# A change to a kernel

A Trainium2 kernel in Tile for eight cores. Each change is traced through the code before it is run; then its result is given, and at the end why.

## The inputs

From the reference program:

~~~python
kernel_name = 'mk_seq_postln_d2_jaxref_r8_db498f'
~~~

The reference program's inputs, by name, type and shape, before any split over the cores:

~~~text
L0_attn_x: bfloat16 [1, 1024, 256]
L0_attn_Wqkv: bfloat16 [256, 768]
L0_attn_bqkv: bfloat16 [768]
L0_attn_Wo: bfloat16 [256, 256]
L0_attn_bo: bfloat16 [256]
L0_ffn_w_gate: bfloat16 [256, 1024]
L0_ffn_w_up: bfloat16 [256, 1024]
L0_ffn_w_down: bfloat16 [1024, 256]
L1_attn_in_proj_w: bfloat16 [1024, 256]
L1_attn_conv_w: bfloat16 [512, 4]
L1_attn_conv_b: bfloat16 [512]
L1_attn_x_proj_w: bfloat16 [48, 512]
L1_attn_dt_proj_w: bfloat16 [512, 16]
L1_attn_dt_proj_b: bfloat16 [512]
L1_attn_A_log: bfloat16 [512, 16]
L1_attn_D: bfloat16 [512]
L1_attn_out_proj_w: bfloat16 [256, 512]
L1_ffn_gate_w: bfloat16 [16, 256]
L1_ffn_w_gate_up: bfloat16 [16, 256, 352]
L1_ffn_w_down: bfloat16 [16, 176, 256]
L1_ffn_shared_gate_up: bfloat16 [256, 704]
L1_ffn_shared_down: bfloat16 [352, 256]
~~~

## The kernel

This version passes the check below. Parts that the changes do not touch are left out, as marked.

~~~python
import numpy as np
import concourse.bass as bass
from concourse import mybir
AF = mybir.ActivationFunctionType
ALU = mybir.AluOpType
BF = mybir.dt.bfloat16
F16 = mybir.dt.float16
F32 = mybir.dt.float32
I32 = mybir.dt.int32
GROUPS = [list(range(8))]
EPS = 1e-5
STEPS = [[0], [1], [2], [3], [4, 5], [6, 7]]
def input_shard_spec():
    return {"L1_attn_A_log": (("core_a", "core_b", "hbm"), None)}
def _tables():
    import ml_dtypes
    bf = ml_dtypes.bfloat16
    p = np.arange(128)
    mk = np.zeros((8, 128, 128), np.float32)
    for r in range(8):
        k = np.maximum(0, -((-(p - r)) // 8))
        for q in range(4):
# ... lines 23 to 27 left out
    ident = np.eye(128, dtype=np.float32)
    sel = np.zeros((128, 8, 8, 16), np.float32)
# ... lines 30 to 34 left out
    for base in (0, 32):
        for n in range(16):
            selbc[base + n, :, n] = 1.0
    sely = np.zeros((128, 4, 32), np.float32)
# ... lines 39 to 42 left out
    big = np.concatenate(
        [ident, mr.reshape(128, 32), sel.reshape(128, 1024), selbc.reshape(128, 128)], axis=1
    )
    return mk.astype(bf), big.astype(bf), np.concatenate([ident, sely.reshape(128, 128)], 1).astype(np.float32)
def hi_view(ap2d):
    return ap2d.bitcast(BF).rearrange("p (n two) -> p n two", two=2)[:, :, 1]
def kernel(tc, ins, outs):
    nc = tc.nc
    V, S, G, T = nc.vector, nc.scalar, nc.gpsimd, nc.tensor
# ... lines 52 to 59 left out
    ) as pp:
        def ps(shape=(128, 512), dt=F32):
            return pp.tile(list(shape), dt, name="ps", tag="ps")
        def pacc(shape=(128, 4, 128), dt=F32):
            return pp.tile(list(shape), dt, name="pacc", tag="pacc", bufs=3)
        def sb(shape, dt, name):
            return wp.tile(list(shape), dt, name=name)
        acm = tc.sbuf_pool(name="attn", bufs=1)
        ap_ = acm.__enter__()
        def sa(shape, dt, name):
            return ap_.tile(list(shape), dt, name=name)
# ... lines 71 to 73 left out
        big = sb([128, 128 + 32 + 1024 + 128], BF, "big")
# ... lines 75 to 111 left out
        wd = sb([128, 2, 4, 256], BF, "wd")
        dma(out=wd[:], in_=ins["L0_ffn_w_down"].rearrange("(f p j) m -> p f j m", f=2, j=4))
        dma(out=big[:, 160:1312], in_=big_d[:, 160:1312])
        win = sb([128, 8, 256], BF, "win")
# ... lines 116 to 121 left out
        wout = sb([128, 2, 512], BF, "wout")
        dma(out=wout[:], in_=ins["L1_attn_out_proj_w"].rearrange("(k p) d -> p k d", p=128))
        xpw = sb([48, 512], BF, "xpw")
# ... lines 125 to 127 left out
        egu = sb([128, 2, 16, 352], BF, "egu")
        def load_egu(k):
            dma(out=egu[:, k], in_=ins["L1_ffn_w_gate_up"].rearrange("e (k p) n -> k p e n", p=128)[k])
        dtw = sb([128, 4, 16], BF, "dtw")
# ... lines 132 to 134 left out
        dtT = sb([81, 4, 128], BF, "dtT")
# ... lines 136 to 140 left out
        cwb = sb([128, 4, 4], BF, "cwb")
        cbb = sb([128, 2, 4], BF, "cbb")
# ... lines 143 to 151 left out
        alog = sb([128, 8], BF, "alog")
        dma(out=alog[:], in_=ins["L1_attn_A_log"].rearrange("(g j) n -> (j n) g", g=8))
        edn = sb([128, 22, 256], BF, "edn")
        dma(out=edn[:], in_=ins["L1_ffn_w_down"].rearrange("e i m -> (e i) m").rearrange("(k p) m -> p k m", p=128))
        gw = sb([16, 256], BF, "gw")
        dma(out=gw[:], in_=ins["L1_ffn_gate_w"][:, :])
        sdn = sb([128, 3, 256], BF, "sdn")
        dma(out=sdn[:, 0:2, :], in_=ins["L1_ffn_shared_down"][0:256].rearrange("(k p) n -> p k n", p=128))
        dma(out=sdn[0:96, 2, :], in_=ins["L1_ffn_shared_down"][256:352])
        ident = big[:, 0:128]
        mr = big[:, 128:160]
        sel = big[:, 160:1184].rearrange("p (g m) -> p g m", g=8)
        selbc = big[:, 1184:1312]
        identf = idf[:, 0:128]
        sely = idf[:, 128:256].rearrange("p (g m) -> p g m", g=4)
        ident16 = sb([128, 128], F16, "ident16")
        V.tensor_copy(ident16[:], ident)
        ones = sb([128, 512], BF, "ones")
# ... lines 170 to 174 left out
        mhalf = sb([128, 1], F32, "mhalf")
        G.memset(mhalf[:], -0.5)
        def layernorm(y, name):
            st = rp.tile([128, 6], F32, name=name + "st", tag="lnst")
            mv = rp.tile([128, 2], F32, name=name + "mv", tag="lnmv")
            ve = rp.tile([128, 1], F32, name=name + "ve", tag="lnve")
            rs = rp.tile([128, 1], F32, name=name + "rs", tag="lnrs")
            V.bn_stats(st[:], y)
            V.bn_aggr(mv[:], st[:])
            V.tensor_scalar(ve[:], mv[:, 1:2], EPS, None, ALU.add)
            G.tensor_tensor(rs[:], ve[:], mhalf[:], ALU.pow)
            return mv, rs
        def transpose_split(xn, dst_hi, dst_lo, pst):
            for k in range(2):
                T.transpose(pst[:, k, :], xn[:, 128 * k : 128 * k + 128], identf)
            S.activation(dst_hi, pst[:], AF.Copy)
            V.tensor_tensor(dst_lo, pst[:], dst_hi, ALU.subtract)
        PE_ONLY = {mybir.EngineType.PE}
# ... lines 193 to 201 left out
        vv = sa([128, 8, 16, 32], BF, "vv")
        def warm(n):
            p = ps()
            for _ in range(n):
                for q in range(4):
                    T.matmul(p[32 * q : 32 * q + 32, :], ones[:, 0:32], ones[:], start=True, stop=True)
        def keep(t_, start=False):
            for q in range(4):
                T.matmul(
                    t_[32 * q : 32 * q + 32, :], zq[:], ones[:], start=start, stop=True, skip_group_check=True
                )
        def xtrans(h):
            pt = pacc((128, 2, 4, 128), BF)
            for b in range(4):
                for k in range(2):
                    T.transpose(pt[:, k, b, :], xall[:, 4 * h + b, 128 * k : 128 * k + 128], ident)
            for k in range(2):
                (V.tensor_copy if k == 0 else S.copy)(
                    xT[:, k, 512 * h : 512 * h + 512], pt[:, k].rearrange("p b s -> p (b s)")
                )
        def qtrans():
            pt = pacc((128, 2, 128), BF)
            for k in range(2):
                T.transpose(pt[:, k, :], xown[:, 128 * k : 128 * k + 128], ident)
            V.tensor_copy(xoT[:], pt[:])
        def qproj():
            pq = pacc((128, 2, 2, 128))
            for c in range(2):
# ... lines 230 to 238 left out
            V.tensor_tensor(ql[:], pq[:], qh[:], ALU.subtract)
        def kproj(c, h):
            p = ps()
            for k in range(2):
# ... lines 243 to 253 left out
            )
        def vproj(b2):
            p = ps((128, 2, 256))
            for b in range(2):
                kb = 2 * b2 + b
                for k in range(2):
                    T.matmul(
                        p[:, b, :], xT[:, k, 128 * kb : 128 * kb + 128], wqkv[:, k, 512:768], start=(k == 0), stop=(k == 1)
                    )
            dst = vv[:, 2 * b2 : 2 * b2 + 2]
            pv = p[:].rearrange("p b (h d) -> p b h d", d=16)
            S.copy(dst[:, :, :, 0:16], pv)
            V.tensor_tensor(dst[:, :, :, 16:32], pv, dst[:, :, :, 0:16], ALU.subtract)
        def scores(step):
            banks = [ps() for _ in range(4)]
            off = 0
            for kb in step:
                tt = 128 - 16 * kb
                ks = slice(128 * kb, 128 * kb + 128)
                qs = slice(16 * kb, 128)
                def dst(g, c):
                    return banks[g][:, off + 2 * c * tt : off + 2 * (c + 1) * tt].rearrange("p (e t) -> p e t", e=2)
                for c in range(2):
# ... lines 277 to 295 left out
        def softnum(step, banks, n0):
            pe = ap_.tile([128, 2048], F32, name="pe", tag="pe", bufs=3)
            pb = pe[:].bitcast(BF).rearrange("p (n two) -> p n two", two=2)
            for g in range(4):
                off = 0
                for kb in step:
                    tt = 128 - 16 * kb
                    def cut(t):
                        return t[:, 4 * off : 4 * off + 16 * tt].rearrange("p (q g t) -> p q g t", q=4, g=4)[:, :, g, :]
                    S.activation(
# ... lines 306 to 313 left out
            return (pb,)
        def weighted(step, pb, po, pl):
            off = 0
            for kb in step:
# ... lines 318 to 340 left out
        rec = sb([128, 128, 4], F32, "rec")
        oT = sb([128, 4, 128], F32, "oT")
        osum = sb([128, 4, 128], F32, "osum")
        oTl = sb([128, 512], BF, "oTl")
        def acc_tiles():
            po = [pacc() for _ in range(2)]
            pl = pacc()
            return [
                t_[:].rearrange("p a x -> p (a x)").rearrange("p (g t two) -> p g t two", g=2, two=2) for t_ in po
            ], pl[:].rearrange("p a x -> p (a x)").rearrange("p (t g) -> p t g", g=4)
        def finish_cols(pl, kb):
            ts = slice(16 * kb, 16 * kb + 16)
            V.reciprocal(rec[:, ts], pl[:, ts])
# ... lines 354 to 369 left out
        with tc.manual_schedule(engines=PE_ONLY):
            warm(4)
            xtrans(0)
            qtrans()
# ... lines 374 to 422 left out
        mv, rs = layernorm(py[:], "ln1")
        x1 = sb([128, 256], F32, "x1")
        V.tensor_scalar(x1[:], py[:], mv[:, 0:1], rs[:], ALU.subtract, ALU.mult)
        acm.__exit__(None, None, None)
        mcm = tc.sbuf_pool(name="mamba", bufs=1, reuse_waits="tile")
        mp = mcm.__enter__()
        def sm_(shape, dt, name):
            return mp.tile(list(shape), dt, name=name)
        x1T = sb([128, 2, 2, 128], F16, "x1T")
        pt = ps((128, 2, 128))
        transpose_split(x1, x1T[:, 0], x1T[:, 1], pt)
        hms = []
        hls = []
        wgv = wg[:].rearrange("p k (f m j) -> p k f j m", f=2, j=4)
        wuv = wu[:].rearrange("p k (f m j) -> p k f j m", f=2, j=4)
        for f in range(2):
            pg = ps((128, 4, 128))
            pu = ps((128, 4, 128))
            for dstt, wv in ((pg, wgv), (pu, wuv)):
                for j in range(4):
                    for n, (hl, k) in enumerate(((0, 0), (0, 1), (1, 0), (1, 1))):
                        T.matmul(dstt[:, j, :], wv[:, k, f, j, :], x1T[:, hl, k, :], start=(n == 0), stop=(n == 3))
            sg = rp.tile([128, 4, 128], F32, name="sg", tag="big", bufs=18)
            h = rp.tile([128, 4, 128], F32, name="h", tag="big", bufs=18)
            kk = rp.tile([128, 4, 128], F32, name="kk", tag="big", bufs=18)
# ... lines 448 to 454 left out
            mx = rp.tile([128, 2, 128], F32, name="mx", tag="mx", bufs=2)
            mn = rp.tile([128, 2, 128], F32, name="mn", tag="mn", bufs=2)
            V.tensor_tensor(mx[:], kp[:, :, 0, :], kp[:, :, 1, :], ALU.max)
            V.tensor_tensor(mn[:], kp[:, :, 0, :], kp[:, :, 1, :], ALU.min)
            t1 = rp.tile([128, 128], F32, name="t1", tag="t1", bufs=2)
            t2 = rp.tile([128, 128], F32, name="t2", tag="t2", bufs=2)
# ... lines 461 to 463 left out
            msk = rp.tile([128, 4, 128], F32, name="msk", tag="big", bufs=18)
# ... lines 465 to 467 left out
            hm = rp.tile([128, 4, 128], F32, name="hm", tag="big", bufs=18)
            hl_ = rp.tile([128, 4, 128], BF, name="hl", tag="hl", bufs=2)
            V.tensor_tensor(hm[:], h[:], msk[:], ALU.mult)
            hmf = hm[:].rearrange("p j t -> p (j t)")
            G.tensor_tensor(hl_[:].rearrange("p j t -> p (j t)"), hmf, hi_view(hmf), ALU.subtract)
            hms.append(hi_view(hmf))
            hls.append(hl_)
        py = ps((128, 256))
        first = True
        for k in range(2):
            for hl in range(2):
# ... lines 479 to 481 left out
                )
                first = False
        for f in range(2):
            for j in range(4):
                T.matmul(
                    py[:], hms[f][:, 128 * j : 128 * j + 128], wd[:, f, j, :], start=False, stop=True, skip_group_check=True,
                )
        for f in range(2):
            for j in range(4):
                T.matmul(
                    py[:], hls[f][:, j, :], wd[:, f, j, :], start=False, stop=True, skip_group_check=True
                )
        mv, rs = layernorm(py[:], "ln2")
        x2 = sb([128, 256], F32, "x2")
        V.tensor_scalar(x2[:], py[:], mv[:, 0:1], rs[:], ALU.subtract, ALU.mult)
        snd = sb([128, 8, 2, 2, 17], F16, "snd")
        pt = ps((128, 2, 129))
# ... lines 499 to 501 left out
        for k in range(2):
            hi = snd[:, :, 0, k, :]
            lo = snd[:, :, 1, k, :]
            body = pt[:, k, 0:128].rearrange("p (s i) -> p s i", i=16)
            tail = pt[:, k, 1:129].rearrange("p (s i) -> p s i", i=16)
            S.copy(hi[:, :, 0:16], body)
            S.copy(hi[:, :, 16:17], tail[:, :, 15:16])
            V.tensor_tensor(lo[:, :, 0:16], body, hi[:, :, 0:16], ALU.subtract)
            V.tensor_tensor(lo[:, :, 16:17], tail[:, :, 15:16], hi[:, :, 16:17], ALU.subtract)
        rcv = sb([128, 8, 2, 2, 17], F16, "rcv")
        with tc.collective(replica_groups=GROUPS, shared_outs=[rcv[:]], sems=1) as cc:
            (sem,) = cc.sems
            inc = cc.remote_dma_broadcast_einops(
# ... lines 515 to 518 left out
            )
            cc.wait_inc(sem, inc, acquire=[rcv[:]])
        winT = sb([128, 2, 8, 128], BF, "winT")
        for k in range(2):
            pt = ps((128, 8, 128), BF)
            for b in range(8):
                T.transpose(pt[:, b, :], win[:, b, 128 * k : 128 * k + 128], ident)
            S.copy(winT[:, k], pt[:])
        xpT = sb([128, 4, 80], BF, "xpT")
        G.memset(xpT[:], 0.0)
        pt = ps((128, 4, 48), BF)
        xpp = sb([48, 4, 8, 16], BF, "xpp")
        G.tensor_copy(xpp[:], xpw[:].rearrange("e (s c a) -> e c s a", c=4, a=16))
        for c in range(4):
            T.transpose(pt[:, c, :], xpp[:, c].rearrange("e s a -> e (s a)"), ident[0:48, 0:48])
        for i in range(3):
            S.copy(xpT[:, :, 32 * i : 32 * i + 16], pt[:, :, 16 * ((i + 1) % 3) : 16 * ((i + 1) % 3) + 16])
        pt = ps((16, 4, 128), BF)
        for c in range(4):
            T.transpose(pt[:, c, :], dtw[:, c, :], ident)
        S.copy(dtT[64:80], pt[:])
        woutT = sb([128, 4, 256], BF, "woutT")
        pt = ps((128, 4, 256), BF)
        wop = sb([128, 2, 4, 8, 16], BF, "wop")
        for k in range(2):
            G.tensor_copy(wop[:, k], wout[:, k].rearrange("p (s c a) -> p c s a", c=4, a=16))
        for c in range(4):
            for k in range(2):
                T.transpose(pt[:, c, 128 * k : 128 * k + 128], wop[:, k, c].rearrange("p s a -> p (s a)"), ident)
        S.copy(woutT[:], pt[:])
        gwT = sb([128, 2, 16], BF, "gwT")
        pt = ps((128, 2, 16), BF)
        for k in range(2):
            T.transpose(pt[:, k, :], gw[:, 128 * k : 128 * k + 128], ident[0:16, 0:16])
        S.copy(gwT[:], pt[:])
        cw = sb([128, 4, 4], F32, "cw")
        cb = sb([128, 2, 4], F32, "cb")
        nega = sb([128, 8], F32, "nega")
        V.tensor_copy(cw[:], cwb[:])
        V.tensor_copy(cb[:], cbb[:])
        S.activation(nega[:], alog[:], AF.Exp)
        V.tensor_scalar(nega[:], nega[:], -1.0, None, ALU.mult)
        rv = rcv[:].rearrange("p r h k i -> p h k i r")
        xa = sm_([128, 4, 128], F32, "xa")
        xal = sm_([128, 4, 128], BF, "xal")
        acc = rp.tile([128, 4, 128], F32, name="acc", tag="big", bufs=18)
        for c2 in range(2):
            p = ps((128, 2, 256))
            for b in range(2):
                c = 2 * c2 + b
                dst = p[:, b, 0:136].rearrange("p (i r) -> p i r", r=8)
                for n, (hl, k) in enumerate(((0, 0), (0, 1), (1, 0), (1, 1))):
                    T.matmul(dst, winT[:, k, c, :], rv[:, hl, k], start=(n == 0), stop=(n == 3))
            for b in range(2):
                c = 2 * c2 + b
                a = acc[:, c, :]
                S.activation(a, p[:, b, 8:136], AF.Identity, scale=cw[:, c, 3:4], bias=cb[:, 0, c : c + 1])
                for k in range(3):
                    V.scalar_tensor_tensor(a, p[:, b, 5 + k : 133 + k], cw[:, c, k : k + 1], a, ALU.mult, ALU.add)
            S.activation(xa[:, 2 * c2 : 2 * c2 + 2], acc[:, 2 * c2 : 2 * c2 + 2], AF.Silu)
            src = xa[:, 2 * c2 : 2 * c2 + 2].rearrange("p c t -> p (c t)")
            V.tensor_tensor(
                xal[:, 2 * c2 : 2 * c2 + 2].rearrange("p c t -> p (c t)"), src, hi_view(src), ALU.subtract
            )
        xah = hi_view(xa[:].rearrange("p c t -> p (c t)"))
        px = ps((128, 128))
        for c in range(4):
            T.matmul(px[0:80, :], xpT[:, c, :], xah[:, 128 * c : 128 * c + 128], start=(c == 0), stop=False)
        for c in range(4):
            T.matmul(px[0:80, :], xpT[:, c, :], xal[:, c, :], start=False, stop=(c == 3))
        xd = sb([128, 2, 128], BF, "xd")
        V.memset(xd[64:96], 1.0)
        S.copy(xd[64:80, 0, :], px[64:80, :])
        V.tensor_tensor(xd[64:80, 1, :], px[64:80, :], xd[64:80, 0, :], ALU.subtract)
        S.copy(xd[0:48, 0, :], px[0:48, :])
        V.tensor_tensor(xd[0:48, 1, :], px[0:48, :], xd[0:48, 0, :], ALU.subtract)
# ... lines 595 to 598 left out
        dts = rp.tile([128, 4, 128], F32, name="dts", tag="big", bufs=18)
        S.activation(dts[:], pd[:], AF.Softplus)
        dsnd = sm_([128, 2, 4, 128], BF, "dsnd")
        usnd = sm_([128, 2, 4, 128], BF, "usnd")
        us = rp.tile([128, 4, 128], F32, name="us", tag="big", bufs=18)
        V.tensor_copy(dsnd[:, 0], dts[:])
        V.tensor_tensor(dsnd[:, 1], dts[:], dsnd[:, 0], ALU.subtract)
        V.tensor_tensor(us[:], dts[:], xa[:], ALU.mult)
        V.tensor_copy(usnd[:, 0], us[:])
        V.tensor_tensor(usnd[:, 1], us[:], usnd[:, 0], ALU.subtract)
        dall = sm_([128, 8, 128], BF, "dall")
        uall = sm_([128, 8, 128], BF, "uall")
        bcall = sm_([128, 8, 2, 128], BF, "bcall")
        with tc.collective(replica_groups=GROUPS, shared_outs=[dall[:], uall[:], bcall[0:48]], sems=3) as cc:
# ... lines 613 to 630 left out
            cc.wait_inc(s2, i2, acquire=[bcall[0:48]])
            cc.wait_inc(s0, i0, acquire=[dall[:]])
            cc.wait_inc(s1, i1, acquire=[uall[:]])
        brep = sm_([128, 1024], F32, "brep")
        crep = sm_([128, 1024], F32, "crep")
        for h in range(2):
            for base, rep in ((0, brep), (32, crep)):
# ... lines 638 to 646 left out
                S.copy(rep[:, 512 * h : 512 * h + 512], p[:])
        pyv = ps()
        dfl = dall[:].rearrange("p r t -> p (r t)")
        ufl = uall[:].rearrange("p r t -> p (r t)")
        prev = {}
        n = 0
        for h in range(2):
            cs = slice(512 * h, 512 * h + 512)
            for g in range(8):
                p1 = ps()
                T.matmul(p1[:], sel[:, g, :], dfl[:, cs], start=True, stop=True)
                p2 = ps()
                T.matmul(p2[:], sel[:, g, :], ufl[:, cs], start=True, stop=True)
                da = rp.tile([128, 512], F32, name="da", tag="big", bufs=18)
                db = rp.tile([128, 512], F32, name="db", tag="big", bufs=18)
                hh = rp.tile([128, 512], F32, name="hs", tag="big", bufs=18)
                hc = rp.tile([128, 512], F32, name="hc", tag="big", bufs=18)
                S.activation(da[:], p1[:], AF.Exp, scale=nega[:, g : g + 1])
                V.tensor_tensor(db[:], p2[:], brep[:, cs], ALU.mult)
                V.tensor_tensor_scan(
                    hh[:], da[:], db[:], 0.0 if h == 0 else prev[g][:, 511:512], ALU.mult, ALU.add
                )
                prev[g] = hh
                G.tensor_tensor(hc[:], hh[:], crep[:, cs], ALU.mult)
                q = 2 * h + g // 4
                T.matmul(
                    pyv[32 * q : 32 * q + 32, :],
                    sely[:, g % 4, :],
                    hc[:],
                    start=(g % 4 == 0),
                    stop=(g % 4 == 3),
                    skip_group_check=True,
                )
        ysb = sm_([64, 1024], F32, "ysb")
        for h in range(2):
            S.copy(ysb[:, 512 * h : 512 * h + 512], pyv[64 * h : 64 * h + 64, :])
        yrc = sm_([128, 4, 128], F32, "yrc")
        with tc.collective(replica_groups=GROUPS, shared_outs=[yrc[:]], sems=1) as cc:
            (sem,) = cc.sems
            inc = cc.remote_dma_broadcast_einops(
                yrc[:], ysb[:], remote_sem=sem, rearrange="R (c a) (S t) -> S (R a) c t", sizes={"a": 16, "t": 128}
            )
            cc.wait_inc(sem, inc, acquire=[yrc[:]])
        x2c = sm_([128, 2, 2, 128], F16, "x2c")
        for hl in range(2):
            for k in range(2):
                G.tensor_copy(x2c[:, hl, k, :].rearrange("p (i r) -> p i r", r=8), rv[:, hl, k, 1:17, :])
        zs = sm_([128, 4, 128], F32, "zs")
        xdz = sm_([128, 4, 128], F32, "xdz")
        pz = ps((128, 4, 128))
        for c in range(4):
            dst = pz[:, c, :].rearrange("p (i r) -> p i r", r=8)
            for n, (hl, k) in enumerate(((0, 0), (0, 1), (1, 0), (1, 1))):
                T.matmul(dst, winT[:, k, 4 + c, :], rv[:, hl, k, 1:17, :], start=(n == 0), stop=(n == 3))
        S.activation(zs[:], pz[:], AF.Silu)
        for c in range(4):
            V.scalar_tensor_tensor(
                xdz[:, c, :], xa[:, c, :], cb[:, 1, c : c + 1], zs[:, c, :], ALU.mult, ALU.mult
            )
        xdzf = xdz[:].rearrange("p c t -> p (c t)")
        xdzl = sm_([128, 512], BF, "xdzl")
        V.tensor_tensor(xdzl[:], xdzf, hi_view(xdzf), ALU.subtract)
        py = ps((128, 256))
        first = True
        for k in range(2):
            for hl in range(2):
                T.matmul(
                    py[:, 128 * k : 128 * k + 128], x2c[:, hl, k, :], ident16[:], start=first, stop=True,
                    skip_group_check=True,
                )
                first = False
        for c in range(4):
            ts = slice(128 * c, 128 * c + 128)
            T.matmul(py[:], hi_view(xdzf)[:, ts], woutT[:, c, :], start=False, stop=True, skip_group_check=True)
            T.matmul(py[:], xdzl[:, ts], woutT[:, c, :], start=False, stop=True, skip_group_check=True)
        yg = rp.tile([128, 512], F32, name="yg", tag="big", bufs=18)
        ygl = sb([128, 512], BF, "ygl")
        V.tensor_tensor(
            yg[:], yrc[:].rearrange("p c t -> p (c t)"), zs[:].rearrange("p c t -> p (c t)"), ALU.mult
        )
        V.tensor_tensor(ygl[:], yg[:], hi_view(yg[:]), ALU.subtract)
        for c in range(4):
            ts = slice(128 * c, 128 * c + 128)
            T.matmul(py[:], hi_view(yg[:])[:, ts], woutT[:, c, :], start=False, stop=True, skip_group_check=True)
        for c in range(4):
            ts = slice(128 * c, 128 * c + 128)
            T.matmul(py[:], ygl[:, ts], woutT[:, c, :], start=False, stop=True, skip_group_check=True)
        mv, rs = layernorm(py[:], "ln3")
        x3 = sb([128, 256], F32, "x3")
        V.tensor_scalar(x3[:], py[:], mv[:, 0:1], rs[:], ALU.subtract, ALU.mult)
        x3T = sb([128, 2, 2, 128], F16, "x3T")
        pt = ps((128, 2, 128))
        transpose_split(x3, x3T[:, 0], x3T[:, 1], pt)
        plg = ps((128, 16))
        for n, (hl, k) in enumerate(((0, 0), (0, 1), (1, 0), (1, 1))):
# ... lines 742 to 757 left out
        pg = ps()
        pu = ps()
# ... lines 760 to 762 left out
        sgs = rp.tile([128, 352], F32, name="sgs", tag="sgs", bufs=2)
        S.activation(sgs[:], pg[:, 0:352], AF.Silu)
        V.tensor_tensor(hmo[:, 2816:3168], sgs[:], pu[:, 0:352], ALU.mult)
        for e in range(16):
# ... lines 767 to 769 left out
            se = rp.tile([128, 176], F32, name="se", tag="se", bufs=3)
# ... lines 771 to 774 left out
        py = ps((128, 256))
        first = True
# ... lines 777 to 783 left out
        order = [(2816 + 128 * i, min(128, 352 - 128 * i), sdn[:, i, :]) for i in range(3)]
        order += [(128 * i, 128, edn[:, i, :]) for i in range(22)]
        for b in range(0, 25, 8):
            blk = order[b : b + 8]
            pt = ps((128, 8, 128), BF)
            hT = rp.tile([128, 8, 128], BF, name="hT", tag="hT", bufs=2)
# ... lines 790 to 817 left out
~~~

## The check

Each version is built for the chip and then run in the instruction-level simulator with its race detector on. The run must end, and the outputs must be finite and agree with the reference within bounds. A version can fail by a data race, a semaphore race, a deadlock, NaN or inf, wrong values, a read of memory that it has not written, or a refusal by the build. The simulator fills memory that was never written with NaN and refuses most reads of bytes that still belong to an earlier tile. Tile gives a tile its slot at its first write; tiles of one tag take their slots in the order in which the code first writes them, while other ready work may be reordered; a deadlock over slots is found when the kernel is built.

## Change 1, to the kernel above

~~~diff
--- before.py
+++ after.py
@@ -64,6 +64,8 @@
             return pp.tile(list(shape), dt, name="pacc", tag="pacc", bufs=3)
         def sb(shape, dt, name):
             return wp.tile(list(shape), dt, name=name)
+        order = tc.manual_schedule(engines={mybir.EngineType.PE})
+        order.__enter__()
         acm = tc.sbuf_pool(name="attn", bufs=1)
         ap_ = acm.__enter__()
         def sa(shape, dt, name):
@@ -172,6 +174,7 @@
         V.memset(zeros[:], 0.0)
         zq = sb([128, 32], BF, "zq")
         V.memset(zq[:], 0.0)
+        warmact = sb([1, 1], F32, "warmact")
         mhalf = sb([128, 1], F32, "mhalf")
         G.memset(mhalf[:], -0.5)
         def layernorm(y, name):
@@ -338,9 +341,9 @@
                             skip_group_check=True,
                         )
                 off += 16 * tt
-        rec = sb([128, 128, 4], F32, "rec")
-        oT = sb([128, 4, 128], F32, "oT")
-        osum = sb([128, 4, 128], F32, "osum")
+        rec = rp.tile([128, 128, 4], F32, name="rec", tag="big", bufs=18)
+        oT = rp.tile([128, 4, 128], F32, name="oT", tag="big", bufs=18)
+        osum = rp.tile([128, 4, 128], F32, name="osum", tag="big", bufs=18)
         oTl = sb([128, 512], BF, "oTl")
         def acc_tiles():
             po = [pacc() for _ in range(2)]
@@ -367,7 +370,7 @@
             )
         bvb = sa([128, 4, 128], BF, "bvb")
         G.tensor_copy(bvb[:], bvq[:].rearrange("p (g o) -> p g o", o=1).broadcast_to([128, 4, 128]))
-        with tc.manual_schedule(engines=PE_ONLY):
+        if True:
             warm(4)
             xtrans(0)
             qtrans()
@@ -420,6 +423,8 @@
             T.matmul(
                 py[:], oTl[:, 128 * g : 128 * g + 128], wo[:, g, :], start=False, stop=True, skip_group_check=True
             )
+        S.activation(warmact[:], mhalf[0:1], AF.Silu)
+        warm(3)
         mv, rs = layernorm(py[:], "ln1")
         x1 = sb([128, 256], F32, "x1")
         V.tensor_scalar(x1[:], py[:], mv[:, 0:1], rs[:], ALU.subtract, ALU.mult)
@@ -431,17 +436,18 @@
         x1T = sb([128, 2, 2, 128], F16, "x1T")
         pt = ps((128, 2, 128))
         transpose_split(x1, x1T[:, 0], x1T[:, 1], pt)
-        hms = []
-        hls = []
         wgv = wg[:].rearrange("p k (f m j) -> p k f j m", f=2, j=4)
         wuv = wu[:].rearrange("p k (f m j) -> p k f j m", f=2, j=4)
-        for f in range(2):
+        P4 = ((0, 0), (0, 1), (1, 0), (1, 1))
+        def gate_up(f):
             pg = ps((128, 4, 128))
             pu = ps((128, 4, 128))
             for dstt, wv in ((pg, wgv), (pu, wuv)):
                 for j in range(4):
-                    for n, (hl, k) in enumerate(((0, 0), (0, 1), (1, 0), (1, 1))):
+                    for n, (hl, k) in enumerate(P4):
                         T.matmul(dstt[:, j, :], wv[:, k, f, j, :], x1T[:, hl, k, :], start=(n == 0), stop=(n == 3))
+            return pg, pu
+        def sparse_act(f, pg, pu):
             sg = rp.tile([128, 4, 128], F32, name="sg", tag="big", bufs=18)
             h = rp.tile([128, 4, 128], F32, name="h", tag="big", bufs=18)
             kk = rp.tile([128, 4, 128], F32, name="kk", tag="big", bufs=18)
@@ -469,10 +475,58 @@
             hl_ = rp.tile([128, 4, 128], BF, name="hl", tag="hl", bufs=2)
             V.tensor_tensor(hm[:], h[:], msk[:], ALU.mult)
             hmf = hm[:].rearrange("p j t -> p (j t)")
-            G.tensor_tensor(hl_[:].rearrange("p j t -> p (j t)"), hmf, hi_view(hmf), ALU.subtract)
-            hms.append(hi_view(hmf))
-            hls.append(hl_)
-        py = ps((128, 256))
+            (G if f == 0 else V).tensor_tensor(hl_[:].rearrange("p j t -> p (j t)"), hmf, hi_view(hmf), ALU.subtract)
+            return hi_view(hmf), hl_
+        winT = sm_([128, 2, 8, 128], BF, "winT")
+        xpT = sm_([128, 4, 80], BF, "xpT")
+        xpp = sm_([48, 4, 8, 16], BF, "xpp")
+        woutT = sm_([128, 4, 256], BF, "woutT")
+        wop = sm_([128, 2, 4, 8, 16], BF, "wop")
+        gwT = sb([128, 2, 16], BF, "gwT")
+        cw = sb([128, 4, 4], F32, "cw")
+        cb = sb([128, 2, 4], F32, "cb")
+        nega = sb([128, 8], F32, "nega")
+        diag = sm_([128, 4, 5, 128], BF, "diag")
+        def prep_small():
+            G.memset(xpT[:], 0.0)
+            G.tensor_copy(xpp[:], xpw[:].rearrange("e (s c a) -> e c s a", c=4, a=16))
+            for k in range(2):
+                G.tensor_copy(wop[:, k], wout[:, k].rearrange("p (s c a) -> p c s a", c=4, a=16))
+            G.tensor_copy(cw[:], cwb[:])
+            G.tensor_copy(cb[:], cbb[:])
+            for c in range(4):
+                for k in range(4):
+                    G.tensor_scalar(diag[:, c, k, :], ident, cw[:, c, k : k + 1], None, ALU.mult)
+                G.tensor_scalar(diag[:, c, 4, :], ident, cb[:, 0, c : c + 1], None, ALU.mult)
+        def prep_win(k):
+            pt = ps((128, 8, 128), BF)
+            for b in range(8):
+                T.transpose(pt[:, b, :], win[:, b, 128 * k : 128 * k + 128], ident)
+            S.copy(winT[:, k], pt[:])
+        def prep_xp():
+            pt = pacc((128, 4, 48), BF)
+            for c in range(4):
+                T.transpose(pt[:, c, :], xpp[:, c].rearrange("e s a -> e (s a)"), ident[0:48, 0:48])
+            for i in range(3):
+                S.copy(xpT[:, :, 32 * i : 32 * i + 16], pt[:, :, 16 * ((i + 1) % 3) : 16 * ((i + 1) % 3) + 16])
+            pt = pacc((16, 4, 128), BF)
+            for c in range(4):
+                T.transpose(pt[:, c, :], dtw[:, c, :], ident)
+            S.copy(dtT[64:80], pt[:])
+        def prep_out():
+            pt = ps((128, 4, 256), BF)
+            for c in range(4):
+                for k in range(2):
+                    T.transpose(pt[:, c, 128 * k : 128 * k + 128], wop[:, k, c].rearrange("p s a -> p (s a)"), ident)
+            S.copy(woutT[:], pt[:])
+            pt = ps((128, 2, 16), BF)
+            for k in range(2):
+                T.transpose(pt[:, k, :], gw[:, 128 * k : 128 * k + 128], ident[0:16, 0:16])
+            S.copy(gwT[:], pt[:])
+        prep_small()
+        pgu = [gate_up(f) for f in range(2)]
+        acts = [sparse_act(f, *pgu[f]) for f in range(2)]
+        py = pacc((128, 256))
         first = True
         for k in range(2):
             for hl in range(2):
@@ -481,34 +535,40 @@
                     skip_group_check=True,
                 )
                 first = False
+        prep_win(0)
+        prep_win(1)
+        prep_xp()
+        prep_out()
         for f in range(2):
+            hmv, hlv = acts[f]
             for j in range(4):
                 T.matmul(
-                    py[:], hms[f][:, 128 * j : 128 * j + 128], wd[:, f, j, :], start=False, stop=True, skip_group_check=True,
-                )
-        for f in range(2):
+                    py[:], hmv[:, 128 * j : 128 * j + 128], wd[:, f, j, :], start=False, stop=True, skip_group_check=True,
+                )
+            if f == 0:
+                warm(2)
             for j in range(4):
-                T.matmul(
-                    py[:], hls[f][:, j, :], wd[:, f, j, :], start=False, stop=True, skip_group_check=True
-                )
+                T.matmul(py[:], hlv[:, j, :], wd[:, f, j, :], start=False, stop=True, skip_group_check=True)
+        warm(2)
         mv, rs = layernorm(py[:], "ln2")
         x2 = sb([128, 256], F32, "x2")
         V.tensor_scalar(x2[:], py[:], mv[:, 0:1], rs[:], ALU.subtract, ALU.mult)
-        snd = sb([128, 8, 2, 2, 17], F16, "snd")
+        snd = sm_([128, 8, 2, 2, 17], F16, "snd")
         pt = ps((128, 2, 129))
         V.memset(pt[:, :, 0:1], 0.0)
         for k in range(2):
             T.transpose(pt[:, k, 1:129], x2[:, 128 * k : 128 * k + 128], identf)
-        for k in range(2):
-            hi = snd[:, :, 0, k, :]
-            lo = snd[:, :, 1, k, :]
-            body = pt[:, k, 0:128].rearrange("p (s i) -> p s i", i=16)
-            tail = pt[:, k, 1:129].rearrange("p (s i) -> p s i", i=16)
-            S.copy(hi[:, :, 0:16], body)
-            S.copy(hi[:, :, 16:17], tail[:, :, 15:16])
-            V.tensor_tensor(lo[:, :, 0:16], body, hi[:, :, 0:16], ALU.subtract)
-            V.tensor_tensor(lo[:, :, 16:17], tail[:, :, 15:16], hi[:, :, 16:17], ALU.subtract)
-        rcv = sb([128, 8, 2, 2, 17], F16, "rcv")
+        warm(2)
+        for n, (c0, i0, i1) in enumerate(((0, 0, 16), (1, 15, 16))):
+            src = pt[:, :, c0 : c0 + 128].rearrange("p k (s i) -> p k s i", i=16)
+            if n:
+                src = src[:, :, :, 15:16]
+                i0, i1 = 16, 17
+            hi = snd[:, :, 0].rearrange("p s k i -> p k s i")[:, :, :, i0:i1]
+            lo = snd[:, :, 1].rearrange("p s k i -> p k s i")[:, :, :, i0:i1]
+            S.copy(hi, src)
+            V.tensor_tensor(lo, src, hi, ALU.subtract)
+        rcv = sm_([128, 8, 2, 2, 17], F16, "rcv")
         with tc.collective(replica_groups=GROUPS, shared_outs=[rcv[:]], sems=1) as cc:
             (sem,) = cc.sems
             inc = cc.remote_dma_broadcast_einops(
@@ -518,68 +578,50 @@
                 rearrange="R p S f -> S p R f",
             )
             cc.wait_inc(sem, inc, acquire=[rcv[:]])
-        winT = sb([128, 2, 8, 128], BF, "winT")
-        for k in range(2):
-            pt = ps((128, 8, 128), BF)
-            for b in range(8):
-                T.transpose(pt[:, b, :], win[:, b, 128 * k : 128 * k + 128], ident)
-            S.copy(winT[:, k], pt[:])
-        xpT = sb([128, 4, 80], BF, "xpT")
-        G.memset(xpT[:], 0.0)
-        pt = ps((128, 4, 48), BF)
-        xpp = sb([48, 4, 8, 16], BF, "xpp")
-        G.tensor_copy(xpp[:], xpw[:].rearrange("e (s c a) -> e c s a", c=4, a=16))
-        for c in range(4):
-            T.transpose(pt[:, c, :], xpp[:, c].rearrange("e s a -> e (s a)"), ident[0:48, 0:48])
-        for i in range(3):
-            S.copy(xpT[:, :, 32 * i : 32 * i + 16], pt[:, :, 16 * ((i + 1) % 3) : 16 * ((i + 1) % 3) + 16])
-        pt = ps((16, 4, 128), BF)
-        for c in range(4):
-            T.transpose(pt[:, c, :], dtw[:, c, :], ident)
-        S.copy(dtT[64:80], pt[:])
-        woutT = sb([128, 4, 256], BF, "woutT")
-        pt = ps((128, 4, 256), BF)
-        wop = sb([128, 2, 4, 8, 16], BF, "wop")
-        for k in range(2):
-            G.tensor_copy(wop[:, k], wout[:, k].rearrange("p (s c a) -> p c s a", c=4, a=16))
-        for c in range(4):
-            for k in range(2):
-                T.transpose(pt[:, c, 128 * k : 128 * k + 128], wop[:, k, c].rearrange("p s a -> p (s a)"), ident)
-        S.copy(woutT[:], pt[:])
-        gwT = sb([128, 2, 16], BF, "gwT")
-        pt = ps((128, 2, 16), BF)
-        for k in range(2):
-            T.transpose(pt[:, k, :], gw[:, 128 * k : 128 * k + 128], ident[0:16, 0:16])
-        S.copy(gwT[:], pt[:])
-        cw = sb([128, 4, 4], F32, "cw")
-        cb = sb([128, 2, 4], F32, "cb")
-        nega = sb([128, 8], F32, "nega")
-        V.tensor_copy(cw[:], cwb[:])
-        V.tensor_copy(cb[:], cbb[:])
-        S.activation(nega[:], alog[:], AF.Exp)
-        V.tensor_scalar(nega[:], nega[:], -1.0, None, ALU.mult)
         rv = rcv[:].rearrange("p r h k i -> p h k i r")
         xa = sm_([128, 4, 128], F32, "xa")
         xal = sm_([128, 4, 128], BF, "xal")
-        acc = rp.tile([128, 4, 128], F32, name="acc", tag="big", bufs=18)
+        xih = sm_([128, 4, 136], BF, "xih")
+        xil = sm_([128, 4, 136], BF, "xil")
+        zs = sm_([128, 4, 128], F32, "zs")
         for c2 in range(2):
             p = ps((128, 2, 256))
             for b in range(2):
                 c = 2 * c2 + b
                 dst = p[:, b, 0:136].rearrange("p (i r) -> p i r", r=8)
-                for n, (hl, k) in enumerate(((0, 0), (0, 1), (1, 0), (1, 1))):
+                for n, (hl, k) in enumerate(P4):
                     T.matmul(dst, winT[:, k, c, :], rv[:, hl, k], start=(n == 0), stop=(n == 3))
+            S.copy(xih[:, 2 * c2 : 2 * c2 + 2], p[:, :, 0:136])
+            V.tensor_tensor(xil[:, 2 * c2 : 2 * c2 + 2], p[:, :, 0:136], xih[:, 2 * c2 : 2 * c2 + 2], ALU.subtract)
+        pz = ps((128, 4, 128))
+        def zproj(c):
+            dst = pz[:, c, :].rearrange("p (i r) -> p i r", r=8)
+            for n, (hl, k) in enumerate(P4):
+                T.matmul(dst, winT[:, k, 4 + c, :], rv[:, hl, k, 1:17, :], start=(n == 0), stop=(n == 3))
+        zproj(0)
+        zproj(1)
+        for c2 in range(2):
+            pc = ps((128, 2, 128))
+            first = True
             for b in range(2):
                 c = 2 * c2 + b
-                a = acc[:, c, :]
-                S.activation(a, p[:, b, 8:136], AF.Identity, scale=cw[:, c, 3:4], bias=cb[:, 0, c : c + 1])
-                for k in range(3):
-                    V.scalar_tensor_tensor(a, p[:, b, 5 + k : 133 + k], cw[:, c, k : k + 1], a, ALU.mult, ALU.add)
-            S.activation(xa[:, 2 * c2 : 2 * c2 + 2], acc[:, 2 * c2 : 2 * c2 + 2], AF.Silu)
+                T.matmul(pc[:, b, :], diag[:, c, 4, :], ones[:, 0:128], start=first, stop=True, skip_group_check=True)
+                first = False
+                for xi in (xih, xil):
+                    for k in range(4):
+                        T.matmul(
+                            pc[:, b, :], diag[:, c, k, :], xi[:, c, 5 + k : 133 + k], start=False, stop=True,
+                            skip_group_check=True,
+                        )
+            S.activation(xa[:, 2 * c2 : 2 * c2 + 2], pc[:], AF.Silu)
             src = xa[:, 2 * c2 : 2 * c2 + 2].rearrange("p c t -> p (c t)")
             V.tensor_tensor(
                 xal[:, 2 * c2 : 2 * c2 + 2].rearrange("p c t -> p (c t)"), src, hi_view(src), ALU.subtract
             )
+        zproj(2)
+        zproj(3)
+        S.activation(zs[:], pz[:], AF.Silu)
+        S.activation(warmact[:], mhalf[0:1], AF.Softplus)
         xah = hi_view(xa[:].rearrange("p c t -> p (c t)"))
         px = ps((128, 128))
         for c in range(4):
@@ -588,24 +630,26 @@
             T.matmul(px[0:80, :], xpT[:, c, :], xal[:, c, :], start=False, stop=(c == 3))
         xd = sb([128, 2, 128], BF, "xd")
         V.memset(xd[64:96], 1.0)
-        S.copy(xd[64:80, 0, :], px[64:80, :])
+        V.tensor_copy(xd[64:80, 0, :], px[64:80, :])
         V.tensor_tensor(xd[64:80, 1, :], px[64:80, :], xd[64:80, 0, :], ALU.subtract)
-        S.copy(xd[0:48, 0, :], px[0:48, :])
-        V.tensor_tensor(xd[0:48, 1, :], px[0:48, :], xd[0:48, 0, :], ALU.subtract)
         pd = ps((128, 4, 128))
         for c in range(4):
             T.matmul(pd[:, c, :], dtT[64:81, c, :], xd[64:81, 0, :], start=True, stop=False)
             T.matmul(pd[:, c, :], dtT[64:80, c, :], xd[64:80, 1, :], start=False, stop=True)
         dts = rp.tile([128, 4, 128], F32, name="dts", tag="big", bufs=18)
         S.activation(dts[:], pd[:], AF.Softplus)
+        V.tensor_copy(xd[0:48, 0, :], px[0:48, :])
+        V.tensor_tensor(xd[0:48, 1, :], px[0:48, :], xd[0:48, 0, :], ALU.subtract)
         dsnd = sm_([128, 2, 4, 128], BF, "dsnd")
         usnd = sm_([128, 2, 4, 128], BF, "usnd")
         us = rp.tile([128, 4, 128], F32, name="us", tag="big", bufs=18)
-        V.tensor_copy(dsnd[:, 0], dts[:])
-        V.tensor_tensor(dsnd[:, 1], dts[:], dsnd[:, 0], ALU.subtract)
+        def flat(t):
+            return t.rearrange("p c t -> p (c t)")
+        S.copy(flat(dsnd[:, 0]), hi_view(flat(dts[:])))
+        G.tensor_tensor(flat(dsnd[:, 1]), flat(dts[:]), hi_view(flat(dts[:])), ALU.subtract)
         V.tensor_tensor(us[:], dts[:], xa[:], ALU.mult)
-        V.tensor_copy(usnd[:, 0], us[:])
-        V.tensor_tensor(usnd[:, 1], us[:], usnd[:, 0], ALU.subtract)
+        S.copy(flat(usnd[:, 0]), hi_view(flat(us[:])))
+        V.tensor_tensor(flat(usnd[:, 1]), flat(us[:]), hi_view(flat(us[:])), ALU.subtract)
         dall = sm_([128, 8, 128], BF, "dall")
         uall = sm_([128, 8, 128], BF, "uall")
         bcall = sm_([128, 8, 2, 128], BF, "bcall")
@@ -631,10 +675,13 @@
             cc.wait_inc(s2, i2, acquire=[bcall[0:48]])
             cc.wait_inc(s0, i0, acquire=[dall[:]])
             cc.wait_inc(s1, i1, acquire=[uall[:]])
+        S.activation(nega[:], alog[:], AF.Exp)
+        V.tensor_scalar(nega[:], nega[:], -1.0, None, ALU.mult)
         brep = sm_([128, 1024], F32, "brep")
         crep = sm_([128, 1024], F32, "crep")
+        warm(3)
         for h in range(2):
-            for base, rep in ((0, brep), (32, crep)):
+            for base, rep_ in ((0, brep), (32, crep)):
                 p = ps()
                 for hl in range(2):
                     T.matmul(
@@ -644,42 +691,97 @@
                         start=(hl == 0),
                         stop=(hl == 1),
                     )
-                S.copy(rep[:, 512 * h : 512 * h + 512], p[:])
-        pyv = ps()
+                S.copy(rep_[:, 512 * h : 512 * h + 512], p[:])
+        x2c = sm_([128, 2, 2, 128], F16, "x2c")
+        xds = sm_([128, 4, 128], F32, "xds")
+        xdz = sm_([128, 4, 128], F32, "xdz")
+        xdzf = flat(xdz[:])
+        xdzl = sm_([128, 512], BF, "xdzl")
+        pyo = pacc((128, 256))
+        def side(n):
+            if n == 2:
+                for hl in range(2):
+                    for k in range(2):
+                        G.tensor_copy(x2c[:, hl, k, :].rearrange("p (i r) -> p i r", r=8), rv[:, hl, k, 1:17, :])
+                first = True
+                for k in range(2):
+                    for hl in range(2):
+                        T.matmul(
+                            pyo[:, 128 * k : 128 * k + 128], x2c[:, hl, k, :], ident16[:], start=first, stop=True,
+                            skip_group_check=True,
+                        )
+                        first = False
+            if n == 3:
+                for c in range(4):
+                    S.activation(xds[:, c, :], xa[:, c, :], AF.Copy, scale=cb[:, 1, c : c + 1])
+            if n == 4:
+                G.tensor_tensor(xdzf, flat(xds[:]), flat(zs[:]), ALU.mult)
+            if n == 7:
+                G.tensor_tensor(xdzl[:], xdzf, hi_view(xdzf), ALU.subtract)
+            if n == 10:
+                for c in range(4):
+                    ts = slice(128 * c, 128 * c + 128)
+                    T.matmul(
+                        pyo[:], hi_view(xdzf)[:, ts], woutT[:, c, :], start=False, stop=True, skip_group_check=True
+                    )
+                    T.matmul(pyo[:], xdzl[:, ts], woutT[:, c, :], start=False, stop=True, skip_group_check=True)
+        pyv = pacc()
+        pyvf = pyv[:].rearrange("p a x -> p (a x)")
         dfl = dall[:].rearrange("p r t -> p (r t)")
         ufl = uall[:].rearrange("p r t -> p (r t)")
+        ysb = sm_([64, 1024], F32, "ysb")
         prev = {}
-        n = 0
-        for h in range(2):
+        units = [(h, g) for h in range(2) for g in range(8)]
+        def spread(h, g):
             cs = slice(512 * h, 512 * h + 512)
-            for g in range(8):
-                p1 = ps()
-                T.matmul(p1[:], sel[:, g, :], dfl[:, cs], start=True, stop=True)
-                p2 = ps()
-                T.matmul(p2[:], sel[:, g, :], ufl[:, cs], start=True, stop=True)
-                da = rp.tile([128, 512], F32, name="da", tag="big", bufs=18)
-                db = rp.tile([128, 512], F32, name="db", tag="big", bufs=18)
-                hh = rp.tile([128, 512], F32, name="hs", tag="big", bufs=18)
-                hc = rp.tile([128, 512], F32, name="hc", tag="big", bufs=18)
-                S.activation(da[:], p1[:], AF.Exp, scale=nega[:, g : g + 1])
+            p1 = ps()
+            T.matmul(p1[:], sel[:, g, :], dfl[:, cs], start=True, stop=True)
+            p2 = ps()
+            T.matmul(p2[:], sel[:, g, :], ufl[:, cs], start=True, stop=True)
+            return p1, p2
+        def collect(h, g, hc):
+            q = 2 * h + g // 4
+            T.matmul(
+                pyvf[32 * q : 32 * q + 32, :],
+                sely[:, g % 4, :],
+                hc[:],
+                start=(g % 4 == 0),
+                stop=(g % 4 == 3),
+                skip_group_check=True,
+            )
+        ahead = [spread(*units[0]), spread(*units[1])]
+        late = []
+        for n, (h, g) in enumerate(units):
+            cs = slice(512 * h, 512 * h + 512)
+            p1, p2 = ahead.pop(0)
+            da = rp.tile([128, 512], F32, name="da", tag="big", bufs=18)
+            db = rp.tile([128, 512], F32, name="db", tag="big", bufs=18)
+            hh = rp.tile([128, 512], F32, name="hs", tag="big", bufs=18)
+            hc = rp.tile([128, 512], F32, name="hc", tag="big", bufs=18)
+            S.activation(da[:], p1[:], AF.Exp, scale=nega[:, g : g + 1])
+            if n % 4 == 2:
+                us_ = rp.tile([128, 512], F32, name="uc", tag="big", bufs=18)
+                S.copy(us_[:], p2[:])
+                G.tensor_tensor(db[:], us_[:], brep[:, cs], ALU.mult)
+            else:
                 V.tensor_tensor(db[:], p2[:], brep[:, cs], ALU.mult)
-                V.tensor_tensor_scan(
-                    hh[:], da[:], db[:], 0.0 if h == 0 else prev[g][:, 511:512], ALU.mult, ALU.add
-                )
-                prev[g] = hh
-                G.tensor_tensor(hc[:], hh[:], crep[:, cs], ALU.mult)
-                q = 2 * h + g // 4
-                T.matmul(
-                    pyv[32 * q : 32 * q + 32, :],
-                    sely[:, g % 4, :],
-                    hc[:],
-                    start=(g % 4 == 0),
-                    stop=(g % 4 == 3),
-                    skip_group_check=True,
-                )
-        ysb = sm_([64, 1024], F32, "ysb")
-        for h in range(2):
-            S.copy(ysb[:, 512 * h : 512 * h + 512], pyv[64 * h : 64 * h + 64, :])
+            V.tensor_tensor_scan(
+                hh[:], da[:], db[:], 0.0 if h == 0 else prev[g][:, 511:512], ALU.mult, ALU.add
+            )
+            prev[g] = hh
+            (V if n == 15 else G).tensor_tensor(hc[:], hh[:], crep[:, cs], ALU.mult)
+            if n + 2 < 16:
+                ahead.append(spread(*units[n + 2]))
+            late.append((h, g, hc))
+            if len(late) > 2:
+                collect(*late.pop(0))
+            side(n)
+            if n == 9:
+                S.copy(ysb[:, 0:512], pyvf[0:64, :])
+        for l in late:
+            collect(*l)
+        S.copy(ysb[:, 512:1024], pyvf[64:128, :])
+        warm(2)
         yrc = sm_([128, 4, 128], F32, "yrc")
         with tc.collective(replica_groups=GROUPS, shared_outs=[yrc[:]], sems=1) as cc:
             (sem,) = cc.sems
@@ -687,50 +789,20 @@
                 yrc[:], ysb[:], remote_sem=sem, rearrange="R (c a) (S t) -> S (R a) c t", sizes={"a": 16, "t": 128}
             )
             cc.wait_inc(sem, inc, acquire=[yrc[:]])
-        x2c = sm_([128, 2, 2, 128], F16, "x2c")
-        for hl in range(2):
-            for k in range(2):
-                G.tensor_copy(x2c[:, hl, k, :].rearrange("p (i r) -> p i r", r=8), rv[:, hl, k, 1:17, :])
-        zs = sm_([128, 4, 128], F32, "zs")
-        xdz = sm_([128, 4, 128], F32, "xdz")
-        pz = ps((128, 4, 128))
-        for c in range(4):
-            dst = pz[:, c, :].rearrange("p (i r) -> p i r", r=8)
-            for n, (hl, k) in enumerate(((0, 0), (0, 1), (1, 0), (1, 1))):
-                T.matmul(dst, winT[:, k, 4 + c, :], rv[:, hl, k, 1:17, :], start=(n == 0), stop=(n == 3))
-        S.activation(zs[:], pz[:], AF.Silu)
-        for c in range(4):
-            V.scalar_tensor_tensor(
-                xdz[:, c, :], xa[:, c, :], cb[:, 1, c : c + 1], zs[:, c, :], ALU.mult, ALU.mult
-            )
-        xdzf = xdz[:].rearrange("p c t -> p (c t)")
-        xdzl = sm_([128, 512], BF, "xdzl")
-        V.tensor_tensor(xdzl[:], xdzf, hi_view(xdzf), ALU.subtract)
-        py = ps((128, 256))
-        first = True
-        for k in range(2):
-            for hl in range(2):
-                T.matmul(
-                    py[:, 128 * k : 128 * k + 128], x2c[:, hl, k, :], ident16[:], start=first, stop=True,
-                    skip_group_check=True,
-                )
-                first = False
-        for c in range(4):
-            ts = slice(128 * c, 128 * c + 128)
-            T.matmul(py[:], hi_view(xdzf)[:, ts], woutT[:, c, :], start=False, stop=True, skip_group_check=True)
-            T.matmul(py[:], xdzl[:, ts], woutT[:, c, :], start=False, stop=True, skip_group_check=True)
+        py = pyo
         yg = rp.tile([128, 512], F32, name="yg", tag="big", bufs=18)
-        ygl = sb([128, 512], BF, "ygl")
-        V.tensor_tensor(
-            yg[:], yrc[:].rearrange("p c t -> p (c t)"), zs[:].rearrange("p c t -> p (c t)"), ALU.mult
-        )
-        V.tensor_tensor(ygl[:], yg[:], hi_view(yg[:]), ALU.subtract)
-        for c in range(4):
-            ts = slice(128 * c, 128 * c + 128)
-            T.matmul(py[:], hi_view(yg[:])[:, ts], woutT[:, c, :], start=False, stop=True, skip_group_check=True)
-        for c in range(4):
-            ts = slice(128 * c, 128 * c + 128)
-            T.matmul(py[:], ygl[:, ts], woutT[:, c, :], start=False, stop=True, skip_group_check=True)
+        ygl = sm_([128, 512], BF, "ygl")
+        for i in range(2):
+            cs = slice(256 * i, 256 * i + 256)
+            V.tensor_tensor(yg[:, cs], flat(yrc[:])[:, cs], flat(zs[:])[:, cs], ALU.mult)
+            V.tensor_tensor(ygl[:, cs], yg[:, cs], hi_view(yg[:])[:, cs], ALU.subtract)
+        for i in range(2):
+            for lo in range(2):
+                for c in (2 * i, 2 * i + 1):
+                    ts = slice(128 * c, 128 * c + 128)
+                    lh = ygl[:, ts] if lo else hi_view(yg[:])[:, ts]
+                    T.matmul(py[:], lh, woutT[:, c, :], start=False, stop=True, skip_group_check=True)
+        warm(2)
         mv, rs = layernorm(py[:], "ln3")
         x3 = sb([128, 256], F32, "x3")
         V.tensor_scalar(x3[:], py[:], mv[:, 0:1], rs[:], ALU.subtract, ALU.mult)
@@ -781,10 +853,10 @@
                     skip_group_check=True,
                 )
                 first = False
-        order = [(2816 + 128 * i, min(128, 352 - 128 * i), sdn[:, i, :]) for i in range(3)]
-        order += [(128 * i, 128, edn[:, i, :]) for i in range(22)]
+        blocks = [(2816 + 128 * i, min(128, 352 - 128 * i), sdn[:, i, :]) for i in range(3)]
+        blocks += [(128 * i, 128, edn[:, i, :]) for i in range(22)]
         for b in range(0, 25, 8):
-            blk = order[b : b + 8]
+            blk = blocks[b : b + 8]
             pt = ps((128, 8, 128), BF)
             hT = rp.tile([128, 8, 128], BF, name="hT", tag="hT", bufs=2)
             for i, (c0, w, _) in enumerate(blk):
@@ -815,3 +887,4 @@
             cc.wait_inc(sem, inc, acquire=[fin[:]])
         dma(out=out[0].rearrange("(r p) f -> p r f", r=8), in_=fin[:])
         mcm.__exit__(None, None, None)
+        order.__exit__(None, None, None)
~~~

### Trace

**Step 1. Inventory, in diff order.**
- `order = tc.manual_schedule(engines={PE})` is entered near the top and left after `mcm.__exit__`. The old inner block becomes `if True`. PE now runs in written order throughout.
- `warmact` [1,1] F32 is new. `rec`, `oT`, `osum` move to tag `big` (18 slots, 2048 B each).
- FFN: split into `gate_up` and `sparse_act`. `py` becomes a `pacc` tile (3 banks). Second `hl_` goes to V.
- Weight preparation moves before the first collective, with many tiles now in the mamba pool; `diag` [128,4,5,128] BF is new.
- `snd` is filled by four instructions instead of eight. `snd`, `rcv` move to `mamba`.
- The convolution becomes matmuls with `diag` on `xih`/`xil`. `zs` moves earlier.
- `xd`, `dsnd`, `usnd` change engines and order. `nega` moves after the second collective.
- Scan loop: `ahead`, `late`, `side`, `uc` tiles, `pyv`/`pyo` in `pacc`.
- Gate tail split in two halves. `order` list renamed `blocks`.

Left out, at least in part: `_tables`, `kproj`, `qproj`, `scores`, `softnum`, `weighted`, the pool arguments and the attention driver. They are not guessed at.

**Step 2. Name clash on `order`.** Would `order.__exit__` hit a list? The list is now `blocks = [...]`, and `blk = blocks[b : b + 8]` follows it. The context object survives to the last line.

**Step 3. PSUM banks through the FFN.** `pacc` has 3 of the 8 banks, leaving at most 5 for `ps`; take 5. `pt` for `x1T` takes 1, and `gate_up(0)`, `gate_up(1)` take 4 more. Then PE writes `py` (pacc), and `prep_win(0)` needs a `ps` bank. `pt` is freed by `transpose_split`, whose readers are S and V. `prep_win(1)` can take the bank of `pg` or `pu` of f=0, freed by `sparse_act(0, ...)`, whose printed inputs need no later PE work. `prep_xp` takes two pacc tiles beside `py`, 3 in all. No PE instruction waits on one written after it.

**Step 4. Moved preparation: is each byte written before its read?** `xpp`, `wop` come from G in `prep_small()`, before the transposes. `xpT` gets `G.memset(xpT[:], 0.0)` and then the three S copies, an overlap that Tile orders. `dtT[64:80]` is written in `prep_xp`, ahead of `pd`. `gwT` and `woutT` come from `prep_out`. `nega` is still written before its first reader, `S.activation(da...)`. `cw` and `cb` precede the `diag` writes on G.

**Step 5. `snd` indices.** n=0: `pt[:, :, 0:128]` as p k s i is [128,2,8,16]; `snd[:, :, 0]` as p k s i, 0:16, has the same shape. n=1: `pt[:, :, 1:129]` cut to 15:16, into 16:17. For s=7 that reads column 1+112+15=128, as the old `tail` did. Each operand has three free dims, as in `vproj`'s subtract. All 17 positions, hi and lo, are written.

**Step 6. `rcv` in reused bytes.** Can a faster peer write into attention tiles still in use here? The pool is opened with `reuse_waits="tile"`, and `shared_outs=[rcv[:]]` declares the destination to the collective. `dall` already lived in this pool under the same declaration, but it came after an earlier exchange, so that case proves less. The Trainium skill does not say how the ready signal is formed; the printed lines show a declared write and no bypass. This stays a small residue of risk.

**Step 7. Convolution arithmetic.** `pc[m,t]` = sum over p of `diag[p,m]` times `xi[p,5+k+t]` = cw[m,k]·xi[m,5+k+t]. For k=3 the slice is 8:136, the old `scale=cw[:, c, 3:4]` term; k=0 is 5:133. `cw` holds bf16 values, so bf16 `diag` is exact. The bias is `diag[:, c, 4, :]` against `ones[:, 0:128]`. The hi and lo parts keep about 16 bits, the scheme used elsewhere.

Flags: b=0's bias matmul has start=True, b=1's has start=False. Does b=1 add onto stale data? The Trainium skill's PSUM page says that a first_mm clears the whole 2 KiB bank's bits on the quadrants written, and that a write on a clear bit overwrites. `pc` is 1024 B in its own bank, so b=1's bias overwrites and its eight taps add.

**Step 8. `pz` held open.** Banks: two `p`, `pz`, two `pc`: five. `zproj(2)` with start=True clears the bits of c=0,1, but those sums are complete and only bits are cleared, not data. Then Silu reads all four. `pz` is freed before the scan loop.

**Step 9. `xd` and the split sends.** `V.memset(xd[64:96], 1.0)` comes before the copy into 64:80, so row 80 stays 1.0 for `dtT[64:81]`. `xd[0:48]` is written before the collective. `dsnd[:,0]` is the truncated upper half and `dsnd[:,1]` subtracts the same `hi_view`, so the pair is consistent. G reads only SBUF here.

**Step 10. Scan loop trips.** Before n=0: spread(0), spread(1), four ps banks. n=0: `da`, `db` consume unit 0, then spread(2) takes the fifth bank and one that unit 0 frees. Middle, n=9: spread(11), append 9, late is 7,8,9, collect(7) runs, then `S.copy(ysb[:, 0:512], pyvf[0:64, :])`. Is the first half complete? collect(0) ran at n=2, so units 0 to 7 are collected by n=9: quadrants 0 and 1 complete. collect(8) starts quadrant 2, and its start clears only that quadrant's bits. n=15: no spread; late 13,14,15 pops 13; the rest follow before the second copy.

**Step 11. `big` slots.** At n=8: eight held `hh`, `hc` of 6 and 7, plus four new: 14. At n=6: six `hh`, two `hc`, five new including `uc`: 13. Some lag on collects still fits in 18. First-write order puts `uc` before `db`, and `db` depends on it, so no inversion. `rec`, `oT`, `osum` die with attention.

**Step 12. `side` and `pyo`.** `pyv` is first written at n=2 by collect(0), `pyo` later in that trip by `side(2)`; two pacc banks, the FFN ones being free. `pyo` gets start=True once; the other matmuls add or overwrite clear columns. xdz = xa·cb·zs: n=3 S, n=4 G, n=7 `xdzl`, n=10 matmuls, producers always earlier. `S.activation(..., AF.Copy, scale=cb[...])` takes a per-partition scale; the Trainium skill's ScalarE pages allow [128,1] pointer operands for scale, while noting that Copy gets its own operand handling. That leaves a minor doubt. The gate tail adds each c's hi and lo once, all start=False.

**Step 13. Remaining.** `warmact` reads `mhalf[0:1]`, set by G's memset. Each `warm` tile is never read and is released after its matmuls. Space: the printed mamba tiles come to roughly 58 KB, replacing attention bytes, while `sb` loses several tiles; the total cannot be formed.

**Step 14. Weighing.** No fault was found. The riskiest new access is `rcv` in reused attention bytes, closed by `shared_outs=[rcv[:]]` with `reuse_waits="tile"`. Behind it stand SBUF space and the Copy scale operand. The forecast is that the version passes.

Verdict before the run: it passes the check (chance of passing: 82 in 100).

### Result

The version passed the check.

## Why change 1 passed

A near version read memory that it had not written, or went out of bounds:

~~~text
concourse.bass_interp.WorkerFailure: Worker process crashed during simulation: 1 (exit code 1), 2 (exit code 1), 3 (exit code 1), 4 (exit code 1), 5 (exit code 1), 6 (exit code 1), 7 (exit code 1), 8 (exit code 1)
Worker 1 raised RuntimeError: Attempt to read data for sbuf tensor nega_957 (id: 74) accessed memory that's uninitialized
(The other workers' errors are in this exception's `raised`, and on stderr.)
~~~

From that version to this one:

~~~diff
--- before.py
+++ after.py
@@ -622,5 +622,5 @@
         zproj(3)
         S.activation(zs[:], pz[:], AF.Silu)
-        S.activation(warmact[:], nega[0:1, 0:1], AF.Softplus)
+        S.activation(warmact[:], mhalf[0:1], AF.Softplus)
         xah = hi_view(xa[:].rearrange("p c t -> p (c t)"))
         px = ps((128, 128))
~~~

Most exposed is the pair of edits around `nega`. Change 1 moves its only writers, `S.activation(nega[:], alog[:], AF.Exp)` and the `V.tensor_scalar` after it, from before the convolution to after the second collective. It also adds activations whose only purpose is their function, so any operand would seem to do.

The near version gave the Softplus one `nega[0:1, 0:1]`. That line stands after `S.activation(zs[:], pz[:], AF.Silu)`, well ahead of the first write of `nega`. Tile can order a read after a write already traced; a later write supplies no data to an earlier read. The simulator stopped with `sbuf tensor nega_957 ... uninitialized`. The message names the buffer, not the instruction; the Softplus line is the reader, being the only line that differs from a version that passed.

Here the operand is `mhalf[0:1]`, filled by `G.memset(mhalf[:], -0.5)` before any layernorm and never rewritten in the printed lines. The in-place `V.tensor_scalar` reads `nega` only after the Exp has written it, and the next reader, `S.activation(da[:], p1[:], AF.Exp, scale=nega[:, g : g + 1])`, comes after both writers. The deciding rule, that a version can fail by a read of memory that it has not written, is the check's, and the message shows it applied.

On a chip. No chip run of this version is shown, and a pass in the simulator leaves that open.

The trace in hindsight. Steps 4 and 13 decided it: one places both `nega` writers before "its first reader", the other names `mhalf`, "set by G's memset". Step 14 ranked `rcv` riskier. Step 4 misnames the first reader of `nega`: it is the in-place `V.tensor_scalar`, which also follows the Exp, so the step's conclusion holds. 

The result settles, for the simulator, the doubts left open: the reused bytes under `rcv`, the Copy with a pointer scale, and the space total. Step 3 leans on `sparse_act`, partly left out; steps 3 and 10 assume five `ps` banks.

To carry over. When a change moves a tile's first write later and adds dummy activations, check that each dummy's operand is written above it, even if its result is never used.
